# Rescheduling of the side work in the attention phase: projection, max, value and output tasks, and the weight-quantization pipeline, across the five engine streams

A Trainium2 kernel in raw Bass, reviewed for correctness before it was run.

## The reference

~~~python
import numpy as np
import jax
import jax.numpy as jnp
def _softmax(x, axis=-1):
    return jax.nn.softmax(x, axis=axis)
def _gelu(x):
    return jax.nn.gelu(x, approximate=True)
def _silu(x):
    return jax.nn.silu(x)
def _sigmoid(x):
    return jax.nn.sigmoid(x)
def _layernorm(x, axis=-1, eps=1e-05):
    m = jnp.mean(x, axis=axis, keepdims=True)
    v = jnp.var(x, axis=axis, keepdims=True)
    return (x - m) / jnp.sqrt(v + eps)
def _scatter_add(tgt, idx, src, axis=0):
    return tgt.at[idx].add(src)
def _segment_sum(src, seg, n):
    return jax.ops.segment_sum(src, seg, n)
kernel_name = 'mk_adaln_ffn_d1_seqx_r4_7fd389'
def setup_inputs(seed: int=0):
    np.random.seed(seed)
    _w = jnp.asarray
    def _rec_inputs():
        import jax
        import jax.numpy as jnp
        _rk = jax.random.key(seed)
        x = 7.22e-05 + 1 * jax.random.normal(jax.random.fold_in(_rk, 1), (16, 256, 512), jnp.float32)
        _lenS = 256 - jax.random.randint(jax.random.fold_in(_rk, 7), (16,), 0, max(1, 256 // 4) + 1, jnp.int32)
        _lenS2 = 256 - jax.random.randint(jax.random.fold_in(_rk, 8), (16,), 0, max(1, 256 // 4) + 1, jnp.int32)
        cond_2048 = jax.random.bernoulli(jax.random.fold_in(_rk, 11), 0.8975, (16, 512)).astype(jnp.float32)
        return (x, cond_2048)
    x, cond_2048 = _rec_inputs()
    def _L0_cond_setup():
        import jax, jax.numpy as jnp
        import numpy as np
        import math
        D_MODEL = 256
        NUM_HEAD = 16
        NEG_INF = -1e+30
        key = jax.random.key(seed)
        k_x, k_m, k_q, k_k, k_v = jax.random.split(key, 5)
        B, C, T = (4, D_MODEL, 512)
        x = jax.random.normal(k_x, (B, C, T), dtype=jnp.float32)
        mask = (jax.random.uniform(k_m, (B, T)) < 0.9).astype(jnp.float32)
        limit = math.sqrt(6.0 / (C + C))
        Wq = jax.random.uniform(k_q, (C, C), minval=-limit, maxval=limit, dtype=jnp.float32)
        Wk = jax.random.uniform(k_k, (C, C), minval=-limit, maxval=limit, dtype=jnp.float32)
        Wv = jax.random.uniform(k_v, (C, C), minval=-limit, maxval=limit, dtype=jnp.float32)
        b = jnp.zeros((1,), dtype=jnp.float32)
        return {'x': x, 'mask': mask, 'Wq': Wq, 'Wk': Wk, 'Wv': Wv, 'b': b}
    _L0_cond_all = _L0_cond_setup()
    _L0_cond_in = {k: v for k, v in _L0_cond_all.items() if k in ('Wq', 'Wk', 'Wv', 'b')}
    del _L0_cond_all
    def _L0_ffn_setup():
        import jax, jax.numpy as jnp
        import numpy as np
        GROUP_SIZE = 64
        def ternary_quant(w_fp32, g=GROUP_SIZE):
            w = w_fp32.astype(jnp.bfloat16)
            w_g = w.reshape(-1, g)
            scale = jnp.clip(jnp.mean(jnp.abs(w_g), axis=-1, keepdims=True), 1e-08, None)
            q = jnp.clip(jnp.round(w_g / scale), -1, 1)
            w_hat = (q * scale).reshape(w.shape)
            return w + jax.lax.stop_gradient(w_hat - w)
        def rms_norm(x):
            eps = jnp.finfo(x.dtype).eps.astype(jnp.float32)
            xf = x.astype(jnp.float32)
            inv = jax.lax.rsqrt(jnp.mean(xf * xf, axis=-1, keepdims=True) + eps)
            return (xf * inv).astype(x.dtype)
        key = jax.random.key(seed)
        k1, k2, k3 = jax.random.split(key, 3)
        B, S, D = (2, 512, 512)
        H = 4 * D
        x = jax.random.normal(k1, (B, S, D), dtype=jnp.float32).astype(jnp.bfloat16)
        w_gate_up = jax.random.normal(k2, (2 * H, D), dtype=jnp.float32) * 0.02
        w_proj = jax.random.normal(k3, (D, H), dtype=jnp.float32) * 0.02
        return {'x': x, 'w_gate_up': w_gate_up, 'w_proj': w_proj}
    _L0_ffn_all = _L0_ffn_setup()
    _L0_ffn_in = {k: v for k, v in _L0_ffn_all.items() if k in ('w_gate_up', 'w_proj')}
    del _L0_ffn_all
    return {'x': x, 'cond_2048': cond_2048, 'L0_cond_Wq': _L0_cond_in['Wq'], 'L0_cond_Wk': _L0_cond_in['Wk'], 'L0_cond_Wv': _L0_cond_in['Wv'], 'L0_cond_b': _L0_cond_in['b'], 'L0_ffn_w_gate_up': _L0_ffn_in['w_gate_up'], 'L0_ffn_w_proj': _L0_ffn_in['w_proj']}
def reference(x, cond_2048, L0_cond_Wq, L0_cond_Wk, L0_cond_Wv, L0_cond_b, L0_ffn_w_gate_up, L0_ffn_w_proj):
    import jax
    import jax.numpy as jnp
    def _L0_cond_ref(x, mask, Wq, Wk, Wv, b):
        import jax, jax.numpy as jnp
        import numpy as np
        import math
        D_MODEL = 256
        NUM_HEAD = 16
        NEG_INF = -1e+30
        B, C, T = x.shape
        H = NUM_HEAD
        Dh = C // H
        def proj(W):
            y = jnp.einsum('oc,bct->bto', W, x)
            return y.reshape(B, T, H, Dh).transpose(0, 2, 1, 3)
        Q, K, V = (proj(Wq), proj(Wk), proj(Wv))
        att = jnp.einsum('bhqd,bhkd->bhqk', Q, K) * (1.0 / math.sqrt(Dh))
        att = att + b[0]
        m = mask[:, None, None, :]
        att = att * m + (1.0 - m) * NEG_INF
        att = jax.nn.softmax(att, axis=-1)
        y = jnp.einsum('bhqk,bhkd->bhqd', att, V)
        y = y.transpose(0, 2, 1, 3).reshape(B, T, C)
        return y.transpose(0, 2, 1)
    def _L0_ffn_ref(x, w_gate_up, w_proj):
        import jax, jax.numpy as jnp
        import numpy as np
        GROUP_SIZE = 64
        def ternary_quant(w_fp32, g=GROUP_SIZE):
            w = w_fp32.astype(jnp.bfloat16)
            w_g = w.reshape(-1, g)
            scale = jnp.clip(jnp.mean(jnp.abs(w_g), axis=-1, keepdims=True), 1e-08, None)
            q = jnp.clip(jnp.round(w_g / scale), -1, 1)
            w_hat = (q * scale).reshape(w.shape)
            return w + jax.lax.stop_gradient(w_hat - w)
        def rms_norm(x):
            eps = jnp.finfo(x.dtype).eps.astype(jnp.float32)
            xf = x.astype(jnp.float32)
            inv = jax.lax.rsqrt(jnp.mean(xf * xf, axis=-1, keepdims=True) + eps)
            return (xf * inv).astype(x.dtype)
        wq_gu = ternary_quant(w_gate_up)
        gu = jnp.einsum('bsd,hd->bsh', x, wq_gu)
        gate, up = jnp.split(gu, 2, axis=-1)
        h = jax.nn.silu(gate) * up
        hn = rms_norm(h)
        wq_p = ternary_quant(w_proj)
        return jnp.einsum('bsh,dh->bsd', hn, wq_p)
    x = x + _L0_ffn_ref(_L0_cond_ref(x, cond_2048, L0_cond_Wq, L0_cond_Wk, L0_cond_Wv, L0_cond_b), L0_ffn_w_gate_up, L0_ffn_w_proj)
    return x
_drawn_inputs = setup_inputs
def setup_inputs(seed=0):
    import zlib
    import numpy as np
    out = dict(_drawn_inputs(seed))
    spreads = {}
    factors = {}
    for name, (base, spread) in spreads.items():
        noise = np.random.default_rng([zlib.crc32(name.encode()), seed]).standard_normal(out[name].shape)
        drawn = base * np.exp(spread * noise) if base else spread * noise
        out[name] = jnp.asarray(drawn.astype(out[name].dtype))
    for name, factor in factors.items():
        out[name] = (out[name] * factor).astype(out[name].dtype)
    return out
~~~

## The kernel before

This version passed the check below.

Parts that the change does not touch are left out, as marked.

~~~python
from contextlib import ExitStack
import concourse.bass as bass
from concourse import mybir
F32 = mybir.dt.float32
F32R = mybir.dt.float32r
BF16 = mybir.dt.bfloat16
ALU = mybir.AluOpType
ACT = mybir.ActivationFunctionType
AX = mybir.AxisListType
P = 128
NB, C, T = 16, 256, 512
NH, DH = 16, 16
GH = 4
NG = NH // GH
CT, TT = C // P, T // P
UNITS = 2 * TT
AV_LAG = 4
FF, D = 2048, 512
FT, KT = FF // P, D // P
QUANT = 64
NEG_INF = -1e30
SCALE = 1.0 / DH ** 0.5
RMS_EPS = 1.1920928955078125e-07
MIN_SCALE = 1.0011717677116394e-08
ROUND_UP = 257.0 / 512.0
Q_PART = (0, 0, 0, 1, 1, 2)
K_PART = (0, 1, 2, 0, 1, 0)
NPROD = len(Q_PART)
ROW_BIAS = NPROD * DH
ROW_MAX = ROW_BIAS + 3
ROWS = ROW_MAX + 3
SHIFT = 2.0 ** 20
CHUNKS = 3
WG = T // QUANT
def wait(eng, sem, value, passed=None):
    if isinstance(value, int) and value <= 0:
        return
    eng.wait_ge(sem, value)
    if passed is not None and not isinstance(value, int):
        eng.sem_inc(passed, 1)
def attention(nc, x, mask, wq, wk, wv, b, w_gate_up, w_proj, parts_d, bias_d, y_d, wgu_d, wp_d):
    with ExitStack() as ctx:
        def sb(name, shape, dt=F32):
            return ctx.enter_context(nc.sbuf_tensor(name, shape, dt))
        def sem(name):
            return ctx.enter_context(nc.semaphore(name))
# ... lines 47 to 81 left out
        sc_ps = [ctx.enter_context(nc.psum_tensor(f"sc_ps{i}", [P, 2, T], F32)) for i in range(2)]
        mx_ps = [ctx.enter_context(nc.psum_tensor(f"mx_ps{i}", [P, T], F32)) for i in range(2)]
        av_ps = ctx.enter_context(nc.psum_tensor("av_ps", [P, T], F32))
        misc = ctx.enter_context(nc.psum_tensor("misc", [P, T], F32))
# ... lines 86 to 96 left out
        mask_in = [sem("mask_in0"), sem("mask_in1")]
        qk_ready = sem("qk_ready")
        qk_copied = sem("qk_copied")
        lead_done = sem("lead_done")
        split_step = sem("split_step")
        qk_split = sem("qk_split")
        parts_out = [sem("parts_out0"), sem("parts_out1")]
        qkx_in = [sem("qkx_in0"), sem("qkx_in1")]
        v_ready = sem("v_ready")
        v_copied = sem("v_copied")
        max_scored = sem("max_scored")
        max_done = sem("max_done")
        max_turned = sem("max_turned")
        max_copied = sem("max_copied")
        max_step = sem("max_step")
        max_split = sem("max_split")
        max_in = sem("max_in")
        scored = sem("scored")
        exp_done = sem("exp_done")
        av_done = sem("av_done")
        av_copied = sem("av_copied")
        y_turned = sem("y_turned")
        y_recip = sem("y_recip")
        y_done = sem("y_done")
        y_out = sem("y_out")
        misc_free = sem("misc_free")
        sp_passed = sem("sp_passed")
        pool_passed = sem("pool_passed")
        wf_in = sem("wf_in")
        w_cast = sem("w_cast")
        w_sum = sem("w_sum")
        w_scale = sem("w_scale")
        w_limit = sem("w_limit")
        w_big = sem("w_big")
        w_step = sem("w_step")
        w_quant = sem("w_quant")
        w_out = sem("w_out")
        CAST_AT = [UNITS + 1, UNITS + 4, UNITS + 5,
                   2 * UNITS + 1, 2 * UNITS + 4, 2 * UNITS + 5, 2 * UNITS + 6, 2 * UNITS + 7, 3 * UNITS]
        SUM_AT = [UNITS + 6, 2 * UNITS + 6, 3 * UNITS + 2]
        def tasks(first, last):
            out = []
            for st in range(NG):
                if not (first and st == 0):
                    out.append((st, 1 if st else 3, "max", st - 1))
                if not last:
                    if st == 0:
                        out += [(st, 1, "qk", 0), (st, 5, "qk", 1), (st, 7, "qk", 2)]
                    if st == 1:
                        out += [(st, 3, "qk", 3)]
                    if st == 3:
                        out += [(st, 5, "v", 0), (st, 7, "v", 1)]
                if not first:
                    if st == 2:
                        out += [(st, 4, "y", 0), (st, 6, "y", 1)]
                    if st == 3:
                        out += [(st, 0, "y", 2), (st, 2, "y", 3)]
            return sorted(out, key=lambda t: (t[0], t[1]))
        def bodies(eng, body):
            body(0, 0, 0, True, False)
            with eng.Fori(0, (NB - 2) // 2) as n:
                body(2 * n + 1, n, 1, False, False)
                body(2 * n + 2, n + 1, 0, False, False)
            body(NB - 1, NB // 2 - 1, 1, False, True)
        block = ctx.enter_context(nc.Block())
        @block.sync
        def _(sp):
            sp.dma_start(xs[:, 0, :, :], x[0].rearrange("(k p) t -> p k t", p=P)).then_inc(x_in[0], 16)
            for i, w in enumerate((wq, wk, wv)):
                sp.dma_start(w_nat[:, i, :, :], w.rearrange("(k p) c -> p k c", p=P)).then_inc(weights_in, 16)
            sp.dma_start(mask_b[:, 0, :], mask[0:1, :].broadcast_to([P, T])).then_inc(mask_in[0], 16)
            sp.dma_start(mask_all[:, :], mask).then_inc(const_in, 16)
            sp.dma_start(b_col[:, :], bass.AP(b.tensor, b.offset, [[0, NB], [1, 1]])).then_inc(const_in, 16)
            def load_x(batch, par):
                sp.dma_start(xs[:, par, :, :], x[batch].rearrange("(k p) t -> p k t", p=P)).then_inc(x_in[par], 16)
                sp.dma_start(mask_b[:, par, :], mask[bass.ds(batch, 1), :].broadcast_to([P, T])).then_inc(mask_in[par], 16)
            def load_w(batch):
                for c in range(2):
                    sp.dma_start(wf[:, c, :], w_gate_up.rearrange("(n c p) d -> n c p d", c=2, p=P)[batch, c]).then_inc(wf_in, 16)
                sp.dma_start(wf[:, 2, :], w_proj.rearrange("(n r) (q d) -> n (r q) d", n=NB, d=T)[batch]).then_inc(wf_in, 16)
            sp.wait_ge(fills, 1)
            for par in range(2):
                for dst, row in ((qx, ROW_BIAS), (kx, ROW_MAX)):
                    sp.dma_start(dst[row:row + 3, par, :, :],
                                 shift_row[:, :].unsqueeze(1).broadcast_to([3, NH, T])).then_inc(shift_in, 16)
            load_x(1, 1)
            def store_parts(batch, par, i):
                tile = 4 * batch + i
                wait(sp, qk_split, tile + 1, sp_passed)
                sp.dma_start(parts_d[par, i // 2, :, P * (i % 2):P * (i % 2) + P, :].rearrange("s c t -> c s t"),
                             parts[:, i % 2, :, :]).then_inc(parts_out[i % 2], 16)
            def load_qkx(batch, par):
                for i in range(2):
                    wait(sp, parts_out[i], 32 * batch + 32, sp_passed)
                for side, (dst, order) in enumerate(((qx, Q_PART), (kx, K_PART))):
                    for g in range(NPROD):
                        sp.dma_start(dst[DH * g:DH * g + DH, par, :, :],
                                     parts_d[par, side, order[g]].rearrange("(h d) t -> d h t", d=DH)).then_inc(qkx_in[par], 16)
                sp.dma_start(kx[ROW_BIAS:ROW_BIAS + 3, par, :, :],
                             bias_d[batch].unsqueeze(1).broadcast_to([3, NH, T])).then_inc(qkx_in[par], 16)
            def load_max(group, par, g):
                wait(sp, max_split, group + 1, sp_passed)
                for i in range(3):
                    sp.dma_start(qx[ROW_MAX + i:ROW_MAX + i + 1, par, GH * g:GH * g + GH, :],
                                 max_p[:, i, :]).then_inc(max_in, 16)
            for i in range(4):
                store_parts(0, 0, i)
            load_w(0)
            sp.wait_ge(bias_step, 5)
            sp.dma_start(bias_d, bias_p[:, :, :]).then_inc(bias_stored, 16)
            sp.wait_ge(bias_stored, 16)
            load_qkx(0, 0)
            def body(batch, uses, par, first, last):
                group = 4 * batch
                if not first:
                    load_max(group - 1, 1 - par, NG - 1)
                if not isinstance(batch, int) or batch + 2 < NB:
                    wait(sp, v_ready, 2 * batch + 2, sp_passed)
                    load_x(batch + 2, par)
                if not last:
                    for i in (0, 1, 2):
                        store_parts(batch + 1, 1 - par, i)
                load_max(group, par, 0)
                if not last:
                    store_parts(batch + 1, 1 - par, 3)
                load_max(group + 1, par, 1)
                if not last:
                    wait(sp, scored, UNITS * group, sp_passed)
                    load_qkx(batch + 1, 1 - par)
                load_max(group + 2, par, 2)
                if not first:
                    wait(sp, y_done, 4 * batch, sp_passed)
                    sp.dma_start(y_d[batch - 1].rearrange("(k p) c -> p k c", p=P), y_s[:, :, :]).then_inc(y_out, 16)
                wait(sp, w_quant, CHUNKS * batch + CHUNKS, sp_passed)
                for c in range(2):
                    sp.dma_start(wgu_d.rearrange("(n c p) d -> n c p d", c=2, p=P)[batch, c], wq2[:, c, :]).then_inc(w_out, 16)
                sp.dma_start(wp_d.rearrange("(n r) (q d) -> n (r q) d", n=NB, d=T)[batch], wq2[:, 2, :]).then_inc(w_out, 16)
                if not last:
                    load_w(batch + 1)
            body(0, 0, 0, True, False)
            with sp.Fori(0, (NB - 4) // 2) as n:
                body(2 * n + 1, n, 1, False, False)
                body(2 * n + 2, n + 1, 0, False, False)
            body(NB - 3, NB // 2 - 2, 1, False, False)
            body(NB - 2, NB // 2 - 1, 0, False, False)
            body(NB - 1, NB // 2 - 1, 1, False, True)
            load_max(4 * NB - 1, 1, NG - 1)
            sp.wait_ge(y_done, 4 * NB)
            sp.dma_start(y_d[NB - 1].rearrange("(k p) c -> p k c", p=P), y_s[:, :, :]).then_inc(y_out, 16)
            sp.wait_ge(y_out, 16 * NB)
            sp.wait_ge(w_out, 16 * CHUNKS * NB)
        @block.gpsimd
        def _(pool):
            pool.memset(ident[:, :], 0.0).then_inc(ident_step, 1)
            pool.wait_ge(ident_step, 1)
            pool.affine_select(out=ident[:, :], in_=ident[:, :], compare_op=ALU.not_equal, fill=1.0, base=0,
                               pattern=[[-1, P]], channel_multiplier=1).then_inc(ident_step, 1)
            def split_qk(batch, i):
# ... lines 255 to 264 left out
                wait(pool, qk_split, tile + 1)
            def split_max(group):
                wait(pool, max_copied, group + 1, pool_passed)
                wait(pool, max_in, 48 * group, pool_passed)
                pool.tensor_copy(max_p[:, 0, :], max_f[:, :]).then_inc(max_step, 1)
                wait(pool, max_step, 3 * group + 1)
                pool.tensor_tensor(max_r[:, 0, :], max_f[:, :], max_p[:, 0, :], ALU.subtract).then_inc(max_step, 1)
                wait(pool, max_step, 3 * group + 2, pool_passed)
                pool.tensor_copy(max_p[:, 1, :], max_r[:, 0, :]).then_inc(max_step, 1)
                wait(pool, max_step, 3 * group + 3)
                pool.tensor_tensor(max_p[:, 2, :], max_r[:, 0, :], max_p[:, 1, :], ALU.subtract).then_inc(max_split, 1)
                wait(pool, max_split, group + 1, pool_passed)
            def weights(batch, c):
                n = CHUNKS * batch + c
                wait(pool, w_big, n + 1, pool_passed)
                if c == 0:
                    wait(pool, w_out, 16 * CHUNKS * batch, pool_passed)
                v3 = [t[:, c, :].rearrange("p (g q) -> p g q", q=QUANT) for t in (wq1, wq2)]
                scale = wscale[:, c, :].unsqueeze(2).broadcast_to([P, WG, QUANT])
                pool.tensor_tensor(wq1[:, c, :], wbig[:, c, :], wsign[:, c, :], ALU.mult).then_inc(w_step, 1)
                wait(pool, w_step, 3 * n + 1)
                pool.tensor_tensor(v3[1], v3[0], scale, ALU.mult).then_inc(w_step, 1)
                wait(pool, w_step, 3 * n + 2)
                pool.tensor_tensor(wq1[:, c, :], wq2[:, c, :], wb[:, c, :], ALU.subtract).then_inc(w_step, 1)
                wait(pool, w_step, 3 * n + 3)
                pool.tensor_tensor(wq2[:, c, :], wb[:, c, :], wq1[:, c, :], ALU.add).then_inc(w_quant, 1)
            pool.wait_ge(fills, 2)
            for i in range(4):
                split_qk(0, i)
            def body(batch, uses, par, first, last):
                group = 4 * batch
                if not last:
                    split_qk(batch + 1, 0)
                if not first:
                    split_max(group - 1)
                if not last:
                    split_qk(batch + 1, 1)
                    split_qk(batch + 1, 2)
                split_max(group)
                if not last:
                    split_qk(batch + 1, 3)
                weights(batch, 0)
                split_max(group + 1)
                weights(batch, 1)
                split_max(group + 2)
                weights(batch, 2)
            bodies(pool, body)
            split_max(4 * NB - 1)
        @block.scalar
        def _(act):
            act.wait_ge(wt_ready, 1)
            for i in range(3):
                act.wait_ge(wt_ready, i + 1)
                act.activation(w_t[:, i, :, :], misc[:, :].rearrange("p (k o) -> p k o", k=CT), ACT.Copy).then_inc(misc_free, 1)
            def copy_q(batch, i):
                wait(act, qk_ready, 4 * batch + i + 1)
                wait(act, qk_split, 4 * batch + i - 1)
                act.activation(qk_f[:, i % 2, :], misc[:, :], ACT.Copy).then_inc(qk_copied, 1)
            def lead(batch, i):
                tile = 4 * batch + i
                wait(act, qk_copied, tile + 1)
                wait(act, parts_out[i % 2], 32 * batch + 16 * (i // 2))
                act.activation(parts[:, i % 2, 0, :], qk_f[:, i % 2, :], ACT.Copy).then_inc(lead_done, 1)
            def copy_v(batch, par, i):
                wait(act, v_ready, 2 * batch + i + 1)
                for k in range(2):
                    act.activation(vx[:, par, 2 * i + k, :, 0:DH],
                                   misc[:, C * k:C * k + C].rearrange("p (h d) -> p h d", d=DH), ACT.Copy).then_inc(v_copied, 1)
            for i in range(4):
                if i < 2:
                    copy_q(0, i)
                lead(0, i)
            act.wait_ge(v_fill, 2)
            copy_v(0, 0, 0)
            copy_v(0, 0, 1)
            def copy_max(group):
                wait(act, max_turned, group + 1)
                wait(act, max_split, group)
                act.activation(max_f[:, :], misc[0:GH * TT, 0:P], ACT.Copy, scale=1.0 / SHIFT).then_inc(max_copied, 1)
            def exps(group, j):
                unit = UNITS * group + j
                k, half = j // 2, j % 2
                wait(act, scored, unit + 1)
                if half == 0:
                    wait(act, av_done, UNITS * (group - 1) + 2 * k + 2)
                act.activation(probs[:, k, 2 * half:2 * half + 2, :], sc_ps[j % 2][:, :, :], ACT.Exp).then_inc(exp_done, 1)
            def copy_av(group, g):
                wait(act, av_done, UNITS * group + UNITS)
                wait(act, y_turned, TT * (group - g) // NG if isinstance(group, int) else group - g)
                act.activation(av_s[:, g, :], av_ps[:, :], ACT.Copy).then_inc(av_copied, 1)
            def cast_w(batch, c, kind):
# ... lines 356 to 360 left out
            def step(batch, par, st, do_tasks, exp_group, av_group, pending):
                for j in range(UNITS):
                    if j == AV_LAG - 1 and av_group is not None:
                        copy_av(av_group, (st + 1) % NG)
                    if exp_group is not None:
                        exps(exp_group, j)
                    if pending:
                        kind, b, bpar, i = pending
                        if kind == "max":
                            copy_max(4 * b + i)
                        elif kind == "qk":
                            if i < 2:
                                copy_q(b, i)
# ... lines 374 to 376 left out
                        pending = None
                    if do_tasks and UNITS * st + j in CAST_AT:
                        n = CAST_AT.index(UNITS * st + j)
                        cast_w(batch, n // 3, n % 3)
                    for (s, at, kind, i) in do_tasks:
                        if (s, at) == (st, j) and kind != "y":
                            pending = (kind, batch, par, i) if kind == "max" else (kind, batch + 1, 1 - par, i)
                return pending
            def body(batch, uses, par, first, last):
                pending = None if first else ("v", batch, par, 1)
                for st in range(NG):
                    s = 4 * batch + st
                    pending = step(batch, par, st, tasks(first, last),
                                   None if first and st < 2 else s - 2, None if first and st < 3 else s - 3, pending)
            bodies(act, body)
            copy_max(4 * NB - 1)
# ... lines 393 to 396 left out
        def _(dve):
# ... lines 398 to 427 left out
            def max_bank(s, par, i):
                n = GH * TT * s + i
                wait(dve, max_scored, n + 1)
                if i == 0:
                    wait(dve, max_turned, s - 1)
                dve.tensor_reduce(out=neg_max[:, par, i:i + 1], in_=mx_ps[i % 2][:, :], axis=AX.X, op=ALU.max,
                                  negate=True).then_inc(max_done, 1)
            def y_tile(batch, i):
                n = TT * batch + i
                wait(dve, y_turned, n + 1)
                if i == 0:
                    wait(dve, y_out, 16 * batch)
                view = misc[:, :].rearrange("p (h e) -> p h e", e=2 * DH)
                dve.reciprocal(rsum[:, i % 2, :], view[:, :, DH]).then_inc(y_recip, 1)
                dve.wait_ge(y_recip, n + 1)
                dve.tensor_tensor(y_s[:, i, :].rearrange("p (h d) -> p h d", d=DH), view[:, :, 0:DH],
                                  rsum[:, i % 2, :].unsqueeze(2).broadcast_to([P, NH, DH]), ALU.mult).then_inc(y_done, 1)
            def sum_w(batch, c):
                wait(dve, w_cast, 3 * (CHUNKS * batch + c) + 3)
                dve.tensor_reduce(out=wabs[:, c, :], in_=wmag[:, c, :].rearrange("p (g q) -> p g q", q=QUANT),
                                  axis=AX.X, op=ALU.add).then_inc(w_sum, 1)
            def scale_w(batch, c):
                wait(dve, w_sum, CHUNKS * batch + c + 1)
                dve.tensor_scalar(wscale[:, c, :], wabs[:, c, :], 1.0 / QUANT, MIN_SCALE, ALU.mult, ALU.max).then_inc(w_scale, 1)
            def limit_w(batch, c):
                wait(dve, w_scale, CHUNKS * batch + c + 1)
                dve.tensor_scalar(wlimit[:, c, :], wscale[:, c, :], ROUND_UP, None, ALU.mult).then_inc(w_limit, 1)
            def compare_w(batch, c):
                wait(dve, w_limit, CHUNKS * batch + c + 1)
                dve.tensor_tensor(wbig[:, c, :].rearrange("p (g q) -> p g q", q=QUANT),
                                  wmag[:, c, :].rearrange("p (g q) -> p g q", q=QUANT),
                                  wlimit[:, c, :].unsqueeze(2).broadcast_to([P, WG, QUANT]), ALU.is_gt).then_inc(w_big, 1)
            def body(batch, uses, par, first, last):
                pending = None
                for st in range(NG):
                    s = 4 * batch + st
                    for j in range(UNITS):
                        max_bank(s, st % 2, 2 * j)
                        if pending:
                            kind, i = pending
                            if kind == "qk":
                                copy_k(batch + 1, uses + par, 1 - par, i)
                            else:
                                y_tile(batch - 1, i)
                            pending = None
                        if UNITS * st + j in SUM_AT:
                            sum_w(batch, SUM_AT.index(UNITS * st + j))
                        for c, at in enumerate(SUM_AT):
                            if UNITS * st + j == at + 1:
                                limit_w(batch, c)
                            if UNITS * st + j == at + 2:
                                compare_w(batch, c)
                        max_bank(s, st % 2, 2 * j + 1)
                        if UNITS * st + j in SUM_AT:
                            scale_w(batch, SUM_AT.index(UNITS * st + j))
                        for (ts, at, kind, i) in tasks(first, last):
                            if (ts, at) == (st, j) and ((kind == "qk" and i >= 2) or kind == "y"):
                                pending = (kind, i)
            bodies(dve, body)
            for i in range(TT):
                y_tile(NB - 1, i)
        @block.tensor
        def _(pe):
            pe.wait_ge(ident_step, 2)
            pe.wait_ge(weights_in, 48)
            for i in range(3):
                if i:
                    pe.wait_ge(misc_free, i)
                for k in range(CT):
                    for o in range(CT):
                        last = pe.transpose(misc[:, C * k + P * o:C * k + P * o + P],
                                            w_nat[:, i, o, P * k:P * k + P], ident[:, :])
                last.then_inc(wt_ready, 1)
            def project_qk(batch, half, par, i):
                wait(pe, x_in[par], 16 * half + 16)
                for k in range(CT):
                    last = pe.matmul(misc[:, :], w_t[:, i // 2, k, P * (i % 2):P * (i % 2) + P], xs[:, par, k, :],
                                     start=(k == 0), stop=(k == CT - 1))
                last.then_inc(qk_ready, 1)
            def project_v(batch, par, i):
                for a in range(2):
                    t0 = P * (2 * i + a)
                    for k in range(CT):
                        last = pe.matmul(misc[:, C * a:C * a + C], xs[:, par, k, t0:t0 + P], w_t[:, 2, k, :],
                                         start=(k == 0), stop=(k == CT - 1))
                last.then_inc(v_ready, 1)
            def turn_max(group, par):
                wait(pe, max_done, GH * TT * group + GH * TT)
                pe.transpose(misc[0:GH * TT, 0:P], neg_max[:, par, :], ident[:, :]).then_inc(max_turned, 1)
            def turn_y(i):
                for g in range(NG):
                    last = pe.transpose(misc[:, P * g:P * g + P], av_s[:, g, P * i:P * i + P], ident[:, :])
                last.then_inc(y_turned, 1)
            def after(kind, batch, i):
                if kind == "w":
                    pe.wait_ge(misc_free, i + 1)
                elif kind == "qk":
                    wait(pe, qk_copied, 4 * batch + i + 1)
                elif kind == "v":
                    wait(pe, v_copied, 4 * batch + 2 * i + 2)
                elif kind == "max":
                    wait(pe, max_copied, 4 * batch + i + 1)
                elif kind == "y":
                    wait(pe, y_done, TT * batch + i + 1)
            after("w", 0, 2)
            for i in range(4):
                if i:
                    after("qk", 0, i - 1)
                project_qk(0, 0, 0, i)
            after("qk", 0, 3)
            project_v(0, 0, 0)
            after("v", 0, 0)
            project_v(0, 0, 1)
            def step(batch, half, par, st, do_tasks, previous, exp, av, with_max, first=False):
# ... lines 542 to 546 left out
                def probs_times_v():
                    a = j - AV_LAG
                    lag = 3 if a < 0 else 2
                    if av if a < 0 else exp:
                        values(s - lag, (st - lag) % NG, par if st >= lag else 1 - par, a % UNITS,
                               batch if st >= lag else batch - 1)
                for j in range(UNITS):
                    k, hh = j // 2, j % 2
                    if with_max:
# ... lines 556 to 558 left out
                    if exp:
                        group, g = s - 2, (st + 2) % NG
                        gpar = par if st >= 2 else 1 - par
                        unit = UNITS * group + j
                        if j == 0:
                            wait(pe, max_in, 48 * group + 48)
                        wait(pe, exp_done, unit - 1)
                        for h in range(2):
                            head = GH * g + 2 * hh + h
# ... lines 568 to 572 left out
                    if j != AV_LAG - 1:
                        probs_times_v()
                    for (ts, at, kind, i) in do_tasks:
                        if (ts, at) != (st, j):
                            continue
                        after(*previous)
                        if kind == "max":
                            turn_max(4 * batch + i, (st - 1) % 2)
                            previous = ("max", batch, i)
                        elif kind == "qk":
                            project_qk(batch + 1, half + par, 1 - par, i)
                            previous = ("qk", batch + 1, i)
                        elif kind == "v":
                            project_v(batch + 1, 1 - par, i)
# ... lines 587 to 598 left out
            def values(group, g, par, a, batch):
                k, half = a // 2, a % 2
                wait(pe, exp_done, UNITS * group + 2 * k + 2)
                if a == 0:
                    wait(pe, av_copied, group)
# ... lines 604 to 610 left out
            def body(batch, uses, par, first, last):
                order = tasks(first, last)
                previous = ("v", batch, 1) if not first else ("v", 0, 1)
                for st in range(NG):
                    previous = step(batch, uses, par, st, order, previous,
                                    not (first and st < 2), not (first and st < 3), True, first)
            bodies(pe, body)
            wait(pe, max_copied, 4 * NB - 1)
            turn_max(4 * NB - 1, 1)
            for st in range(2):
                step(NB, NB // 2, 0, st, [], None, True, True, False)
            for a in range(UNITS - AV_LAG, UNITS):
                values(4 * NB - 1, NG - 1, 1, a, NB - 1)
            wait(pe, max_copied, 4 * NB)
# ... lines 625 to 629 left out
def feed_forward(nc, x, y_d, wgu_d, wp_d, out):
    PAIRS = NB // 2
    N = 2 * C
    with ExitStack() as ctx:
        def sb(name, shape, dt=F32):
            return ctx.enter_context(nc.sbuf_tensor(name, shape, dt))
        def sem(name):
            return ctx.enter_context(nc.semaphore(name))
# ... lines 638 to 656 left out
        with ExitStack() as inner:
            ident_b = inner.enter_context(nc.sbuf_tensor("ident_b", [P, P], BF16))
            gu_n = inner.enter_context(nc.sbuf_tensor("gu_n", [P, 2 * FT, D], BF16))
            p_n = inner.enter_context(nc.sbuf_tensor("p_n", [P, KT, FF], BF16))
            banks = [inner.enter_context(nc.psum_tensor(f"wt_ps{i}", [P, KT, P], BF16)) for i in range(4)]
            idb = inner.enter_context(nc.semaphore("idb"))
            w_in = [inner.enter_context(nc.semaphore(f"w_in{i}")) for i in range(5)]
            turned = inner.enter_context(nc.semaphore("turned"))
            copied = [inner.enter_context(nc.semaphore(f"wcopied{i}")) for i in range(2)]
            block = inner.enter_context(nc.Block())
            TILES = 3 * FT
            Q = 2 * FT // 4
# ... lines 669 to 684 left out
            def _(pe):
                pe.wait_ge(idb, 2)
                for t in range(TILES):
# ... lines 688 to 693 left out
                    for k in range(KT):
                        src = gu_n[:, t, P * k:P * k + P] if t < 2 * FT else p_n[:, k, P * (t - 2 * FT):P * (t - 2 * FT) + P]
                        last = pe.transpose(banks[t % 4][:, k, :], src, ident_b[:, :])
                    last.then_inc(turned, 1)
# ... lines 698 to 725 left out
        gate_ps = [ctx.enter_context(nc.psum_tensor(f"gate_ps{i}", [P, N], F32)) for i in range(2)]
        up_ps = [ctx.enter_context(nc.psum_tensor(f"up_ps{i}", [P, N], F32)) for i in range(2)]
        out_ps = [ctx.enter_context(nc.psum_tensor(f"out_ps{i}", [P, D], F32)) for i in range(4)]
# ... lines 729 to 767 left out
        def _(pool):
# ... lines 769 to 771 left out
            def add_squares(n, par, more):
                for f in range(FT):
                    wait(pool, sq_done, FT * n + f + 1, pool_passed)
                    if f == 0:
                        wait(pool, ssq_summed, n - 1, pool_passed)
                        pool.tensor_copy(ssq[:, par, :], sq[:, f % 2, :]).then_inc(ssq_done, 1)
                    else:
                        wait(pool, ssq_done, FT * n + f)
                        pool.tensor_tensor(ssq[:, par, :], ssq[:, par, :], sq[:, f % 2, :], ALU.add).then_inc(ssq_done, 1)
# ... lines 781 to 790 left out
            def body(n, par, first=False, last=False):
                between = add_squares(n, par, not last)
                next(between)
                if not first:
                    inverse(n - 1)
                for _ in between:
# ... lines 797 to 804 left out
        def _(act):
# ... lines 806 to 822 left out
            def body(n, par, first=False, last=False):
                for f in range(FT):
                    tile(n, f)
                    lead(n, f)
                    if not last and 4 <= f < 4 + KT:
                        if f == 4:
                            wait(act, up_ready, FT * n)
                        lead_y(act, n + 1, 1 - par, f - 4)
                    if f == 0 and not first:
                        copy_raw(n - 1)
            body(0, 0, True)
# ... lines 834 to 839 left out
        def _(dve):
# ... lines 841 to 861 left out
            def body(n, par, first=False):
                for f in range(FT):
                    tile(n, f)
                    if not first:
                        if f == 1:
                            inverse(n - 1, 1 - par)
# ... lines 868 to 879 left out
        def _(pe):
# ... lines 881 to 899 left out
            def body(n, par, first=False):
                wait(pe, y_split, KT * n + KT)
                for f in range(FT):
# ... lines 903 to 910 left out
                    if f == 0:
                        if not first:
                            project(n - 1, FT - 1)
                    else:
                        if f == 1 and not first:
                            sum_squares(n - 1, 1 - par)
                        project(n, f - 1)
# ... lines 918 to 924 left out
def adaln_ffn(nc, x, mask, wq, wk, wv, b, w_gate_up, w_proj, out):
    parts_d = nc.dram_tensor("parts_d", [2, 2, 3, C, T], BF16, kind="Internal").ap()
    bias_d = nc.dram_tensor("bias_d", [NB, 3, T], BF16, kind="Internal").ap()
    y_d = nc.dram_tensor("y_d", [NB, T, C], F32, kind="Internal").ap()
    wgu_d = nc.dram_tensor("wgu_d", [2 * FF, D], BF16, kind="Internal").ap()
    wp_d = nc.dram_tensor("wp_d", [D, FF], BF16, kind="Internal").ap()
    attention(nc, x, mask, wq, wk, wv, b, w_gate_up, w_proj, parts_d, bias_d, y_d, wgu_d, wp_d)
    feed_forward(nc, x, y_d, wgu_d, wp_d, out)
_INS = ["x", "cond_2048", "L0_cond_Wq", "L0_cond_Wk", "L0_cond_Wv", "L0_cond_b", "L0_ffn_w_gate_up", "L0_ffn_w_proj"]
_OUTS = [((16, 256, 512), "float32")]
def kernel(**inputs):
# ... lines 936 to 941 left out
    for name in _INS:
        a = _np.ascontiguousarray(inputs[name])
        arrays[f"in_{name}_dram"] = a
        args.append(nc.dram_tensor(f"in_{name}_dram", a.shape, _mybir.dt.from_np(a.dtype), kind="ExternalInput").ap())
    for i, (shape, dtype) in enumerate(_OUTS):
        dt = _mybir.dt.from_np(_np.dtype(dtype))
        args.append(nc.dram_tensor(f"out_{i}_dram", shape, dt, kind="ExternalOutput").ap())
# ... lines 949 to 953 left out
~~~

## The change

The change spreads the work that shares the single `misc` PSUM bank more evenly over the 32 units of a batch. The q/k projections move to two per step, and the two v projections move to unit 5 of steps 2 and 3. Weight casts start earlier, and each chunk's sum, scale, limit and compare are spaced out so that the Vector engine does not stall on its own results. GpSimd splits the next group's maxima before it starts on weights, and the sync queue stores the first q/k parts before it waits for the previous group's maxima.

~~~diff
--- before.py
+++ after.py
@@ -130,26 +130,28 @@
         w_big = sem("w_big")
         w_step = sem("w_step")
         w_quant = sem("w_quant")
         w_out = sem("w_out")
-        CAST_AT = [UNITS + 1, UNITS + 4, UNITS + 5,
-                   2 * UNITS + 1, 2 * UNITS + 4, 2 * UNITS + 5, 2 * UNITS + 6, 2 * UNITS + 7, 3 * UNITS]
-        SUM_AT = [UNITS + 6, 2 * UNITS + 6, 3 * UNITS + 2]
+        CAST_AT = [5, 7, 8, 9, 11, 12, 16, 18, 20]
+        SUM_AT = [9, 13, 21]
+        COMPARE_AT = [13, 21, 29]
         def tasks(first, last):
             out = []
             for st in range(NG):
                 if not (first and st == 0):
-                    out.append((st, 1 if st else 3, "max", st - 1))
+                    out.append((st, 1 if st > 1 else 3, "max", st - 1))
                 if not last:
                     if st == 0:
-                        out += [(st, 1, "qk", 0), (st, 5, "qk", 1), (st, 7, "qk", 2)]
+                        out += [(st, 1, "qk", 0), (st, 5, "qk", 1)]
                     if st == 1:
-                        out += [(st, 3, "qk", 3)]
+                        out += [(st, 1, "qk", 2), (st, 5, "qk", 3)]
+                    if st == 2:
+                        out += [(st, 5, "v", 0)]
                     if st == 3:
-                        out += [(st, 5, "v", 0), (st, 7, "v", 1)]
+                        out += [(st, 5, "v", 1)]
                 if not first:
                     if st == 2:
-                        out += [(st, 4, "y", 0), (st, 6, "y", 1)]
+                        out += [(st, 4, "y", 0), (st, 7, "y", 1)]
                     if st == 3:
                         out += [(st, 0, "y", 2), (st, 2, "y", 3)]
             return sorted(out, key=lambda t: (t[0], t[1]))
         def bodies(eng, body):
@@ -207,15 +209,17 @@
             sp.wait_ge(bias_stored, 16)
             load_qkx(0, 0)
             def body(batch, uses, par, first, last):
                 group = 4 * batch
+                if not last:
+                    store_parts(batch + 1, 1 - par, 0)
                 if not first:
                     load_max(group - 1, 1 - par, NG - 1)
                 if not isinstance(batch, int) or batch + 2 < NB:
                     wait(sp, v_ready, 2 * batch + 2, sp_passed)
                     load_x(batch + 2, par)
                 if not last:
-                    for i in (0, 1, 2):
+                    for i in (1, 2):
                         store_parts(batch + 1, 1 - par, i)
                 load_max(group, par, 0)
                 if not last:
                     store_parts(batch + 1, 1 - par, 3)
@@ -302,10 +306,10 @@
                     split_qk(batch + 1, 2)
                 split_max(group)
                 if not last:
                     split_qk(batch + 1, 3)
+                split_max(group + 1)
                 weights(batch, 0)
-                split_max(group + 1)
                 weights(batch, 1)
                 split_max(group + 2)
                 weights(batch, 2)
             bodies(pool, body)
@@ -469,18 +473,18 @@
                                 copy_k(batch + 1, uses + par, 1 - par, i)
                             else:
                                 y_tile(batch - 1, i)
                             pending = None
-                        if UNITS * st + j in SUM_AT:
-                            sum_w(batch, SUM_AT.index(UNITS * st + j))
-                        for c, at in enumerate(SUM_AT):
-                            if UNITS * st + j == at + 1:
-                                limit_w(batch, c)
-                            if UNITS * st + j == at + 2:
-                                compare_w(batch, c)
+                        unit = UNITS * st + j
+                        if unit - 1 in SUM_AT:
+                            scale_w(batch, SUM_AT.index(unit - 1))
                         max_bank(s, st % 2, 2 * j + 1)
-                        if UNITS * st + j in SUM_AT:
-                            scale_w(batch, SUM_AT.index(UNITS * st + j))
+                        if unit - 1 in SUM_AT:
+                            limit_w(batch, SUM_AT.index(unit - 1))
+                        if unit in COMPARE_AT:
+                            compare_w(batch, COMPARE_AT.index(unit))
+                        if unit in SUM_AT:
+                            sum_w(batch, SUM_AT.index(unit))
                         for (ts, at, kind, i) in tasks(first, last):
                             if (ts, at) == (st, j) and ((kind == "qk" and i >= 2) or kind == "y"):
                                 pending = (kind, i)
             bodies(dve, body)
~~~

## The check

The check is the build for the chip, then a run in the instruction-level simulator with its race detector on. The run must end, and the outputs must be finite and agree with the reference within bounds. The ways it can end:

A. it passes
B. a data race: two accesses to the same memory (SBUF, PSUM or DRAM) that nothing orders, a PSUM bank conflict among them
C. a semaphore race: a wait that different increments can meet, or an increment or clear that is not ordered with a wait and can change what the wait sees
D. deadlock or hang: instructions wait on each other for ever, whether the build finds the cycle, the simulator stops, or the run times out
E. NaN or inf turns up in an output or on the way
F. wrong values: finite, but they differ from the reference by more than the check allows
G. a read of memory that was never written or still holds another tile's data, or an access out of bounds
H. the build refuses the kernel: no space, an operand or instruction that the hardware rules do not allow, or a check of the builder such as low-precision accumulation
I. the chip stops the program with an error

## The review, before the run

**Least trusted place: the v copy on ScalarE across bodies.** The scalar `step` sets `pending` at the unit of a task and performs it one unit later. In the old table, v1 stood at `(st, 7, "v", 1)` in step 3. Its copy therefore fell past the end of the body, and the next body re-created it with `pending = None if first else ("v", batch, par, 1)`.

The new table has `out += [(st, 5, "v", 1)]`. `pending` is set at (3,5), `copy_v` runs at (3,6), and `pending` becomes None inside the same body. No hunk touches the scalar `body`, so every body except batch 0 still begins with `("v", batch, par, 1)`. It runs `copy_v(batch, par, 1)` a second time at (0,0), after `exps(.., 0)`.

Counts: the prologue leaves `v_copied` at 4. Body 0 adds 2 at (2,6) and 2 at (3,6), giving 8. Body 1 opens on PE with `previous = ("v", 1, 1)`. Its wait is `v_copied >= 4*1 + 2*1 + 2 = 8`, which the first copy already meets.

PE then runs `project_qk(2, .., 0)` at (0,1) and writes all of `misc`. ScalarE's duplicate copy reads all of `misc` at (0,0), and its only wait, `v_ready`, was met long before.

No other wait saves it. At j=1 PE waits for `exp_done >= unit - 1 = 8*group`, which covers only the previous group's exps. The values at j=1 wait on an older group. The first PE wait that implies the duplicate has finished is the j=3 one, which needs `exps(.., 1)`. The matmul write and the activation read of `misc` are unordered.

The Trainium skill's page "PSUM — Partial Sum Buffer" describes exactly this pair, a TensorE write against a ScalarE read in one bank, as a collision with wrong data.

The duplicate also adds 2 to `v_copied`, making 10 in body 1. The later wait after v0 of batch 2, `4*2 + 2 = 10`, is then met before that copy runs, so the y1 transpose at (2,7) can overwrite `misc` under it. The surplus grows by 2 per batch. It can only release waits early, so it causes no hang.

**Checked and found safe**
- `vx` reuse by the earlier v0: values of the previous batch end at (2,3). ScalarE's `copy_av` at (2,3) waits for `av_done`, and the v0 copy follows at (2,6).
- `xs` reuse: `load_x` still waits `v_ready, 2 * batch + 2`.
- Scalar `pending` within a body: non-y tasks sit at (0,1),(0,3),(0,5),(1,1),(1,3),(1,5),(2,1),(2,5),(3,1),(3,5), so none overwrites another.
- Vector `pending`: y1 at (2,7) carries to (3,0) and is cleared before y2 is set there.
- Max path: `copy_max` at (1,4), (2,2), (3,2) follows pool's `split_max` order. Moving `split_max(group + 1)` ahead of `weights(batch, 0)` only relaxes it.
- Sync order: `store_parts(batch + 1, .., 0)` needs `split_qk(batch + 1, 0)`, which pool runs before `split_max(group - 1)`, so there is no cycle.
- `parts_d` reuse is ordered through PE's wait for the loaded q/k before the next projection.
- Weights: casts finish at units 8, 12, 20 and sums run at 9, 13, 21. Scale and limit run at 10, 14, 22 and compares at 13, 21, 29. The counts for `w_sum`, `w_scale`, `w_limit` and `w_big` match in chunk order.
- `wf` reload: `load_w(batch + 1)` still follows the wait for all three `w_quant` increments. The unit 5 cast depends on nothing later in its own body.
- Shapes, dtypes, allocations and arithmetic are unchanged.

Batch 0 has no duplicate, so the first exposure is the start of batch 1. Without a detector the outcome could be wrong values; with one, the unordered `misc` accesses should be reported first.

A 4%, B 85%, C 3%, D 3%, E 0.5%, F 3%, G 0.5%, H 0.5%, I 0.5%
Forecast: B

## The result

The version failed with a data race.

~~~text
RaceCondition: Single-core race (core 0)
WRITE(vx) without proper synchronization with prior op WRITE(vx) which is Activation instruction #50, but this WRITE is only synchronized with Activation instructions through #49.
Prior Instruction I-1357 : ACT Activation wait:S[v_ready]>=4 out=[dt.float32@vx_set+3072:[[4096, 128], [32, 16], [1, 16]]] in=[dt.float32@misc_set:[[512, 128], [1, 256]], 0, 1, 0] func=ActivationFunctionType.Copy  update:S[v_copied]++1
Current Instruction I-1392 : ACT Activation wait:S[v_ready]>=R[Activation_tmp_1389] out=[dt.float32@vx_set+3072:[[4096, 128], [32, 16], [1, 16]]] in=[dt.float32@misc_set:[[512, 128], [1, 256]], 0, 1, 0] func=ActivationFunctionType.Copy  update:S[v_copied]++1
~~~

## The repair

A later version passed the same check. Against the failing version:

~~~diff
--- before.py
+++ after.py
@@ -381,19 +381,19 @@
                         pending = None
                     if do_tasks and UNITS * st + j in CAST_AT:
                         n = CAST_AT.index(UNITS * st + j)
                         cast_w(batch, n // 3, n % 3)
                     for (s, at, kind, i) in do_tasks:
                         if (s, at) == (st, j) and kind != "y":
                             pending = (kind, batch, par, i) if kind == "max" else (kind, batch + 1, 1 - par, i)
                 return pending
             def body(batch, uses, par, first, last):
-                pending = None if first else ("v", batch, par, 1)
+                pending = None
                 for st in range(NG):
                     s = 4 * batch + st
                     pending = step(batch, par, st, tasks(first, last),
                                    None if first and st < 2 else s - 2, None if first and st < 3 else s - 3, pending)
             bodies(act, body)
             copy_max(4 * NB - 1)
             for st in range(2):
                 step(NB, 0, st, [], 4 * NB + st - 2, 4 * NB + st - 3, None)
             copy_av(4 * NB - 1, NG - 1)
~~~

## Why

**The fault.** Two pieces of code disagree about who performs the second v copy. The scalar `step` records a task in `pending` at the task's unit and performs it one unit later. The old entry `(st, 7, "v", 1)` stood at the last unit of step 3, so its copy fell beyond the body. The body threw that `pending` away, and the next body rebuilt it with `pending = None if first else ("v", batch, par, 1)`.

The change moved the entry to `out += [(st, 5, "v", 1)]`. `copy_v` now runs at unit 6 of step 3 and `pending` is cleared inside the same body. The scalar `body` was not touched, so the next body makes the same copy again at unit 0 of step 0.

**How the message arises.** The prior instruction waits for `S[v_ready]>=4`. In `copy_v` that value is `2 * batch + i + 1`, so batch is 1 and i is 1. It is an immediate because body 0 is straight-line code. The current instruction has the same output and input patterns, but its wait value is in a register. It is the rebuilt copy in the first trip of the Fori, where batch is 1 again. Both write the same block of `vx`.

Before the rebuilt copy, ScalarE runs `exps` for group 2, unit 0, which waits for `scored` to reach 8*2 + 0 + 1 = 17. PE computes that score after `wait(pe, exp_done, unit - 1)`, that is, after 15 exps. The fifteenth is group 1, unit 6.

In `step` that exp stands directly before the first copy. The wait chain therefore reaches the instruction just before the copy and stops there, which matches "through #49" against #50.

A count in code order agrees: 13 activations before body 0, then 15 exps, 9 casts, 6 q copies and leads, 3 max copies, 2 v copies and 1 `copy_av`, which makes 49. It assumes one activation per cast and one lead per qk task, and both places are partly left out.

PE's own wait for `v_copied` comes only at unit 1 of the new body, so it cannot carry the first copy into that score. The detector does not accept program order on ScalarE as an order between the two writes.

**The repair.** `pending = None` at the top of the scalar `body` is the only changed line. It removes the second copy, so it cures the fault rather than hiding it. Every v copy after the two that the prologue makes for batch 0 is now made by the table, and `v_copied` rises by 4 per batch, as the PE waits expect.

The new `CAST_AT`, `SUM_AT` and `COMPARE_AT`, the Vector hunk, the `split_max` swap and the earlier `store_parts` all stayed in the version that passed. They have nothing to do with the failure.

**Not settled.** By the code, the extra copy also reads `misc` while PE may project q into it, and its surplus increments release later PE waits early. The run stopped at the `vx` pair, so neither consequence was shown. Moving the entry back to unit 7 should also restore the match (not run).

## On a chip

The reported pair alone writes one block twice from one in-order engine, and nothing shown says that this pair would do harm on a chip. The duplicate could do harm through `misc`: by the code, PE's next projection may write that bank while ScalarE reads it, which the Trainium skill's page "PSUM — Partial Sum Buffer" describes as a collision that ends with status 1004 and mostly wrong read data, and a copy that comes after the projection would put q values into `vx`. No run above shows this.

## The review in hindsight

The review found the cause and the letter. The deciding step was to follow `pending` across the body boundary: it set `(st, 5, "v", 1)` against the untouched `pending = None if first else ("v", batch, par, 1)` and saw the copy made twice.

Its prediction of the first report was off. It wrote "the unordered `misc` accesses should be reported first", but the tool named the two ScalarE writes to `vx`. Its line on `vx` tested only the earlier v0 against the readers, and it never asked whether the duplicate was ordered after the first copy.

The numbers were within reach. The exp before the duplicate needs `scored` of 17, that score needs `exp_done` of 15, and the fifteenth exp stands just before the first copy. The duplicate also comes at unit 0, one unit ahead of PE's projection.

## What to carry to other kernels

When work is deferred by one slot and a boundary is bridged by hand, moving the work off the last slot makes the bridge stale. After any change to a schedule table, list for each engine what is still pending at the end of a body and compare it with what the next body assumes. Count the copies and the semaphore increments per trip as well. The race detector here wanted a semaphore chain even between two writes by the same engine, so an instruction issued twice can be reported against itself.
